# A change to a kernel

A Trainium2 kernel in Tile for eight cores. Each change is traced through the code before it is run; then its result is given, and at the end why.

## The inputs

From the reference program:

~~~python
kernel_name = 'mk_adj_resnorm_d2_adj_256_572df4'
def setup_float32(seed: int = 0):
    np.random.seed(seed)
    _w = jnp.asarray
    def _rec_inputs():
        import jax
        import jax.numpy as jnp
        _gk = jax.random.key(0)
        x = -0.0002928 + 1 * jax.random.normal(jax.random.fold_in(_gk, 1), (16, 1024, 256), jnp.float32)
        _a = jax.random.bernoulli(jax.random.fold_in(_gk, 2), 0.015625, (1024, 1024))
        _a = jnp.logical_or(_a, jnp.swapaxes(_a, -1, -2))
        _a = jnp.logical_or(_a, jnp.eye(1024, dtype=bool))
        _af = _a.astype(jnp.float32)
        _af = _af * jax.random.uniform(jax.random.fold_in(_gk, 3), (1024, 1024), jnp.float32, 0.05, 5.06092)
        adj = _af
        return x, adj
    x, adj = _rec_inputs()
    def _L0_gnn_setup():
        import jax, jax.numpy as jnp
        import numpy as np
        HEADS = 4
        key = jax.random.key(0)
        k1, k2, k3 = jax.random.split(key, 3)
        B, N, C = (16, 1024, 256)
        x = jax.random.normal(k1, (B, N, C), dtype=jnp.float32)
        para = jnp.ones((1, C, 32, 32), dtype=jnp.float32)
        adj = jax.random.normal(k2, (N, N), dtype=jnp.float32)
        kv_w = jax.random.normal(k3, (C, 2 * C), dtype=jnp.float32) * 0.02
        return {'x': x, 'para': para, 'adj': adj, 'kv_w': kv_w}
    _L0_gnn_all = _L0_gnn_setup()
    _L0_gnn_in = {k: v for k, v in _L0_gnn_all.items() if k in ('para', 'kv_w', )}
    del _L0_gnn_all
    def _L1_gnn_setup():
        import jax, jax.numpy as jnp
        import numpy as np
        N = 6890
        B = 32
        IN_DIM = 256
        HID_DIM = 128
        def _make_adj(key):
            a = jax.random.uniform(key, (N, N), dtype=jnp.float32)
            a = (a < 0.001).astype(jnp.float32)
            a = jnp.maximum(a, a.T)
            deg = jnp.sum(a, axis=1, keepdims=True)
            return a / jnp.maximum(deg, 1.0)
        def _graph_conv(x, adj, w_loop, w_neigh, b):
            loop = jnp.einsum('bnd,dh->bnh', x, w_loop)
            neigh = jnp.einsum('nm,bmh->bnh', adj, jnp.einsum('bnd,dh->bnh', x, w_neigh))
            return loop + neigh + b
        key = jax.random.key(0)
        k = jax.random.split(key, 8)
        s1 = 1.0 / np.sqrt(IN_DIM)
        s2 = 1.0 / np.sqrt(HID_DIM)
        return {'x': jax.random.normal(k[0], (B, N, IN_DIM), dtype=jnp.float32), 'adj': _make_adj(k[1]), 'w1_loop': jax.random.normal(k[2], (IN_DIM, HID_DIM), dtype=jnp.float32) * s1, 'w1_neigh': jax.random.normal(k[3], (IN_DIM, HID_DIM), dtype=jnp.float32) * s1, 'b1': jnp.zeros((HID_DIM,), dtype=jnp.float32), 'w2_loop': jax.random.normal(k[4], (HID_DIM, IN_DIM), dtype=jnp.float32) * s2, 'w2_neigh': jax.random.normal(k[5], (HID_DIM, IN_DIM), dtype=jnp.float32) * s2, 'b2': jnp.zeros((IN_DIM,), dtype=jnp.float32)}
    _L1_gnn_all = _L1_gnn_setup()
    _L1_gnn_in = {k: v for k, v in _L1_gnn_all.items() if k in ('w1_loop', 'w1_neigh', 'b1', 'w2_loop', 'w2_neigh', 'b2', )}
    del _L1_gnn_all
    return {
        "x": x,
        "adj": adj,
        "L0_gnn_para": _L0_gnn_in["para"],
        "L0_gnn_kv_w": _L0_gnn_in["kv_w"],
        "L1_gnn_w1_loop": _L1_gnn_in["w1_loop"],
        "L1_gnn_w1_neigh": _L1_gnn_in["w1_neigh"],
        "L1_gnn_b1": _L1_gnn_in["b1"],
        "L1_gnn_w2_loop": _L1_gnn_in["w2_loop"],
        "L1_gnn_w2_neigh": _L1_gnn_in["w2_neigh"],
        "L1_gnn_b2": _L1_gnn_in["b2"],
    }
def setup_inputs():
    return {k: jnp.asarray(v).astype(jnp.bfloat16) for k, v in setup_float32(0).items()}
~~~

## The kernel

This version passes the check below.

~~~python
import concourse.bass as bass
import concourse.tile as tile
from concourse import mybir
from concourse.libnrt import (
    PhysicalAddress,
    get_dma_mask_from_physical,
    logical_to_physical_core_id,
)
from concourse.masks import make_identity
_N_CORES = 8
F32 = mybir.dt.float32
BF16 = mybir.dt.bfloat16
F16 = mybir.dt.float16
ACT = mybir.ActivationFunctionType
ALU = mybir.AluOpType
NB = 2
N = 1024
C = 256
REC_LO = 1e-30
REC_HI = 1e26
def input_shard_spec():
    return {"x": (("core_a", "core_b", "hbm"), None, None)}
class Background:
    def __init__(self):
        self.gens = []
        self.ready = {}
        self.t = 0.0
        self.hold = None
    def push(self, gen):
        self.gens.append(gen)
        self.ready[id(gen)] = self.t
    def _advance(self, gen):
        try:
            kind, ns = next(gen)
        except StopIteration:
            self.gens.remove(gen)
            self.hold = None
            return
        if kind != "gap":
            self.t += ns
        self.hold = gen if kind == "hold" else None
        self.ready[id(gen)] = self.t + (ns if kind == "gap" else 0)
    def fill(self, until):
        while self.t < until:
            gen = self.hold or next((g for g in self.gens if self.ready[id(g)] <= self.t), None)
            if gen is None:
                return
            self._advance(gen)
    def finish(self, gen):
        while gen in self.gens:
            ready = [g for g in self.gens if self.ready[id(g)] <= self.t]
            if self.hold:
                self._advance(self.hold)
            elif gen in ready:
                self._advance(gen)
            elif ready:
                self._advance(ready[0])
            else:
                self.t = min(self.ready[id(g)] for g in self.gens)
    def flush(self):
        while self.gens:
            self.finish(self.gens[0])
def kernel(tc: tile.TileContext, ins: dict, outs: list) -> None:
    nc = tc.nc
    x, adj = ins["x"], ins["adj"]
    out = outs[0]
    kscale = (1.0 + 1e-06) / (8.0 + 1e-06)
    from contextlib import ExitStack
    with ExitStack() as ctx:
        const = ctx.enter_context(tc.sbuf_pool(name="const", bufs=1))
        keep = ctx.enter_context(tc.sbuf_pool(name="keep", bufs=1))
        psum = ctx.enter_context(tc.psum_pool(name="psum", bufs=3))
        ctx.enter_context(tc.manual_schedule(engines={mybir.EngineType.PE}))
        bg = Background()
        pid = nc.sync.partition_id()
        nc.scalar.preload_act_table(ACT.Exp)
        xT = [keep.tile([128, 2, N], BF16, name=f"xT{b}") for b in range(NB)]
        x_nat = [keep.tile([128, 8, C], BF16, name=f"xn{b}") for b in range(NB)]
        adj_n = keep.tile([128, 8, N], BF16, name="adj_n")
        adjT = keep.tile([128, 8, N], BF16, name="adjT")
        para = const.tile([128, 2, N], BF16, name="para")
        kvw = const.tile([128, 2, 2 * C], BF16, name="kvw")
        w1n = const.tile([128, 2, 128], BF16, name="w1n")
        w1l = const.tile([128, 2, 128], BF16, name="w1l")
        w2n = const.tile([128, C], BF16, name="w2n")
        w2l = const.tile([128, C], BF16, name="w2l")
        b1b = const.tile([128, 1], BF16, name="b1b")
        b1 = const.tile([128, 1], F32, name="b1")
        b2p = const.tile([128, C], BF16, name="b2p")
        ones = const.tile([128, 128], BF16, name="ones")
        ident = const.tile([128, 128], BF16, name="ident")
        mhalf = const.tile([128, 8], F32, name="mhalf")
        adj_v = adj[:, :].rearrange("(t p) m -> p t m", p=128)
        nc.sync.dma_start_transpose(out=xT[0][:], in_=x[0])
        nc.sync.dma_start(out=kvw[:], in_=ins["L0_gnn_kv_w"][:, :].rearrange("(k p) m -> p k m", p=128))
        for t in range(0, 8, 4):
            nc.sync.dma_start(out=adj_n[:, t:t + 4, 0:512], in_=adj_v[:, t:t + 4, 0:512])
        nc.sync.dma_start(out=x_nat[0][:], in_=x[0].rearrange("(t p) c -> p t c", p=128))
        pv_ = ins["L0_gnn_para"][:, :, :, :].rearrange("a (k p) h w -> p (a k) (h w)", p=128)
        nc.sync.dma_start(out=para[:], in_=pv_)
        nc.sync.dma_start(out=adj_n[:, :, 512:1024], in_=adj_v[:, :, 512:1024])
        nc.sync.dma_start_transpose(out=xT[1][:], in_=x[1])
        nc.sync.dma_start(out=x_nat[1][:], in_=x[1].rearrange("(t p) c -> p t c", p=128))
        nc.vector.memset(ones[:], 1.0)
        nc.gpsimd.memset(mhalf[:], -0.5)
        make_identity(nc, ident[:])
        nc.sync.dma_start(out=w1n[:], in_=ins["L1_gnn_w1_neigh"][:, :].rearrange("(k p) m -> p k m", p=128))
        nc.sync.dma_start(out=w1l[:], in_=ins["L1_gnn_w1_loop"][:, :].rearrange("(k p) m -> p k m", p=128))
        nc.sync.dma_start(out=w2n[:], in_=ins["L1_gnn_w2_neigh"][:, :])
        nc.sync.dma_start(out=w2l[:], in_=ins["L1_gnn_w2_loop"][:, :])
        nc.sync.dma_start(out=b1b[:], in_=ins["L1_gnn_b1"][:].unsqueeze(1))
        nc.gpsimd.memset(b2p[:], 0.0)
        nc.sync.dma_start(out=b2p[0:1, :], in_=ins["L1_gnn_b2"][:].unsqueeze(0))
        nc.gpsimd.tensor_copy(out=b1[:], in_=b1b[:])
        nc.sync.dma_start_transpose(out=adjT[:], in_=adj[:, :])
        c_bc = [keep.tile([128, 512 if b == 0 else N], F32, name=f"cbc{b}") for b in range(NB)]
        nbias = [keep.tile([128, 8], F32, name=f"nb{b}") for b in range(NB)]
        kT = [keep.tile([128, 2, N], BF16, name=f"kT{b}") for b in range(NB)]
        qT = [keep.tile([128, 2, N], BF16, name=f"qT{b}") for b in range(NB)]
        vA = [keep.tile([128, 8, 4, 65], BF16, name=f"vA{b}") for b in range(NB)]
        recs = [keep.tile([128, 8, 4], F32, name=f"recs{b}") for b in range(NB)]
        for b in range(NB):
            nc.gpsimd.memset(vA[b][:, :, :, 64:65], 1.0)
        ph = ctx.enter_context(tc.sbuf_pool(name="ph", bufs=2))
        wgp = ctx.enter_context(tc.sbuf_pool(name="wgp", bufs=9))
        pp = ctx.enter_context(tc.sbuf_pool(name="pp", bufs=17))
        l1 = ctx.enter_context(tc.sbuf_pool(name="l1", bufs=1))
        stage = nc.dram_tensor("stage", [8, NB, N * C], BF16)
        def wtile(shape, dt=F32):
            return psum.tile(shape, dt, tag="w", name="w", bufs=2)
        def stile(shape):
            return psum.tile(shape, F32, tag="s", name="s")
        def evac(eng, out, in_):
            if eng == "a":
                nc.scalar.activation(out=out, in_=in_, func=ACT.Copy)
            else:
                nc.vector.tensor_copy(out=out, in_=in_)
        cps = {}
        def nb_part(b):
            w2 = wtile([128, 8])
            for t in range(8):
                for k in range(2):
                    nc.tensor.matmul(w2[:, t:t + 1], lhsT=xT[b][:, k, t * 128:(t + 1) * 128], rhs=ones[:, 0:1],
                                     start=(k == 0), stop=(k == 1))
            nc.vector.tensor_scalar(out=nbias[b][:], in0=w2[:], scalar1=-1.0 / 512.0, scalar2=None, op0=ALU.mult)
        def c_part(b, h, w):
            for k in range(2):
                nc.tensor.matmul(w, lhsT=ones[:], rhs=xT[b][:, k, h * 512:(h + 1) * 512], start=(k == 0), stop=(k == 1))
        def cstats(b):
            nb_part(b)
            yield "pe", 500
            for h in range(2):
                w = wtile([128, 512])
                c_part(b, h, w[:])
                nc.vector.tensor_copy(out=c_bc[b][:, h * 512:(h + 1) * 512], in_=w[:])
                yield "pe", 525
        def k_part(b, kc, h, w):
            for k in range(2):
                nc.tensor.matmul(w, lhsT=kvw[:, k, kc * 128:(kc + 1) * 128], rhs=xT[b][:, k, h * 512:(h + 1) * 512],
                                 start=(k == 0), stop=(k == 1))
        def v_part(b, t, w):
            for k in range(2):
                nc.tensor.matmul(w, lhsT=xT[b][:, k, t * 128:(t + 1) * 128], rhs=kvw[:, k, C:2 * C],
                                 start=(k == 0), stop=(k == 1))
        def v_evac(b, t0, t1_, w, eng):
            evac(eng, vA[b][:, t0:t1_, :, 0:64], w.rearrange("p t (h d) -> p t h d", h=4))
        def kproj(b):
            for kc in range(2):
                for h in range(2):
                    w = wtile([128, 512])
                    k_part(b, kc, h, w[:])
                    evac("v", kT[b][:, kc, h * 512:(h + 1) * 512], w[:])
                    yield "pe", 525
        def vproj(b):
            for g in range(4):
                w = wtile([128, 2, C])
                for j in range(2):
                    v_part(b, g * 2 + j, w[:, j, :])
                v_evac(b, g * 2, g * 2 + 2, w[:], "v")
                yield "pe", 525
        wg = {}
        def wg_unit(b, h, u, sub_eng):
            th = ph.tile([128, 2, 512], F16, name="th", bufs=3)
            if h is None:
                nc.scalar.activation(out=th[:].rearrange("p a m -> p (a m)"), in_=c_bc[b][:], func=ACT.Tanh,
                                     bias=nbias[b][:, u:u + 1], scale=1.0 / 512.0)
                aj = adj_n[:, u, :].rearrange("p (a m) -> p a m", a=2)
            else:
                src = cps[b][:, 0:512] if h == 0 else c_bc[b][:]
                for j in range(2):
                    nc.scalar.activation(out=th[:, j, :], in_=src, func=ACT.Tanh,
                                         bias=nbias[b][:, 2 * u + j:2 * u + j + 1], scale=1.0 / 512.0)
                aj = adj_n[:, 2 * u:2 * u + 2, h * 512:(h + 1) * 512]
            thi = th[:].bitcast(mybir.dt.uint16)
            nc.vector.tensor_scalar(out=thi, in0=thi, scalar1=0x7FFF, scalar2=None, op0=ALU.bitwise_and)
            if sub_eng == "p":
                nc.gpsimd.tensor_scalar(out=th[:], in0=th[:], scalar1=1.0, scalar2=-1.0, op0=ALU.mult, op1=ALU.add)
            else:
                nc.vector.tensor_scalar(out=th[:], in0=th[:], scalar1=1.0, scalar2=None, op0=ALU.subtract)
            g = wgp.tile([128, 2, 512], BF16, name="wgt")
            nc.vector.tensor_tensor(out=g[:], in0=th[:], in1=aj, op=ALU.mult)
            for j in range(2):
                if h is None:
                    wg[b, j, u] = g[:, j, :]
                else:
                    wg[b, h, 2 * u + j] = g[:, j, :]
        def wg_units(b, h, sub_eng):
            for u in range(8 if h is None else 4):
                wg_unit(b, h, u, sub_eng)
                act(1100)
                yield "gap", 1500
        def g_evac(b, h, ct, w):
            tmp = ph.tile([128, 512], BF16, name="gtmp", bufs=1)
            nc.vector.tensor_tensor(out=tmp[:], in0=w, in1=para[:, ct, h * 512:(h + 1) * 512], op=ALU.mult)
            nc.vector.tensor_scalar(out=qT[b][:, ct, h * 512:(h + 1) * 512], in0=tmp[:], scalar1=-1.0, scalar2=0.0,
                                    op0=ALU.mult, op1=ALU.max)
        def gpart(b, h):
            for ct in range(2):
                w = wtile([128, 512])
                for t in range(8):
                    nc.tensor.matmul(w[:], lhsT=x_nat[b][:, t, ct * 128:(ct + 1) * 128], rhs=wg[b, h, t],
                                     start=(t == 0), stop=(t == 7))
                    if t % 2:
                        yield "hold", 525
                g_evac(b, h, ct, w[:])
            for t in range(8):
                wg.pop((b, h, t))
            flags.add(("g", b, h))
        def chain(*gens):
            for g in gens:
                yield from g
        flags = set()
        def after(f0, f1, gen):
            while f0 not in flags or f1 not in flags:
                yield "gap", 300
            yield from gen
        pre = {}
        Pt = {}
        sched = {"act": 0.0, "done": []}
        def act(ns):
            sched["act"] = max(sched["act"], bg.t) + ns
        def step(b, h, pr, mt):
            s = stile([128, 2, 512])
            for i in range(2):
                nc.tensor.matmul(s[:, i, :], lhsT=kT[b][i * 64:(i + 1) * 64, pr, mt * 128:(mt + 1) * 128],
                                 rhs=qT[b][i * 64:(i + 1) * 64, pr, h * 512:(h + 1) * 512], start=True, stop=True)
            p = pp.tile([128, 2, 512], BF16, name="p")
            nc.scalar.activation(out=p[:], in_=s[:], func=ACT.Exp, scale=float(kscale))
            Pt[b, h, pr, mt] = p
            if len(sched["done"]) >= 3:
                bg.t = max(bg.t, sched["done"][-3])
            bg.t += 263 if mt % 2 == 0 else 480
            sched["act"] = max(sched["act"], bg.t + 150) + 904
            sched["done"].append(sched["act"])
        def pre_tile(b, h):
            if (b, h) not in pre:
                pre[b, h] = l1.tile([128, 4, C], BF16, name="pre", bufs=2)
            return pre[b, h]
        def pv_norm(b, h, pr, i, w, j0, j1):
            rec = recs[b][:, (h * 2 + pr) * 2 + i, j0:j1]
            nc.vector.reciprocal(out=rec, in_=w[:, j0:j1, 64])
            c0 = pr * 128 + i * 64
            nc.vector.tensor_tensor(out=pre_tile(b, h)[:, j0:j1, c0:c0 + 64], in0=w[:, j0:j1, 0:64],
                                    in1=rec.unsqueeze(2).to_broadcast([128, j1 - j0, 64]), op=ALU.mult)
        def pv(b, h, pr):
            yield "gap", 1300
            ps = [Pt.pop((b, h, pr, mt)) for mt in range(8)]
            for i in range(2):
                w = wtile([128, 4, 65])
                for j in range(4):
                    for mt in range(8):
                        nc.tensor.matmul(w[:, j, :], lhsT=ps[mt][:, i, j * 128:(j + 1) * 128],
                                         rhs=vA[b][:, mt, pr * 2 + i, :], start=(mt == 0), stop=(mt == 7))
                    yield "hold", 290
                pv_norm(b, h, pr, i, w, 0, 4)
            flags.add(("pv", b, h, pr))
        def ln_stats(src, j0, j1, eps, mv, rs):
            n = j1 - j0
            st = l1.tile([128, 4, 6], F32, name="st", bufs=4)
            ve = l1.tile([128, 4], F32, name="ve", bufs=4)
            for j in range(n):
                nc.vector.bn_stats(out=st[:, j, :], in_=src[:, j, :])
            for j in range(n):
                nc.vector.bn_aggr(out=mv[:, j0 + j, :], in_=st[:, j, :])
            nc.vector.tensor_scalar(out=ve[:, 0:n], in0=mv[:, j0:j1, 1], scalar1=float(eps), scalar2=None, op0=ALU.add)
            nc.gpsimd.tensor_tensor(out=rs[:, j0:j1], in0=ve[:, 0:n], in1=mhalf[:, 0:n], op=ALU.pow)
        y3 = {}
        t1 = {}
        yT = {}
        hT = {}
        uT = {}
        def l1_tiles(b):
            if b not in yT:
                yT[b] = l1.tile([128, 2, N], BF16, name="yT", bufs=2)
                t1[b] = l1.tile([128, 8, 128], BF16, name="t1", bufs=2)
                hT[b] = l1.tile([128, N], BF16, name="h1T", bufs=2)
                uT[b] = l1.tile([128, N], BF16, name="uT", bufs=2)
                for h in range(2):
                    y3[b, h] = l1.tile([128, 4, C], BF16, name="y3", bufs=4)
        def front_stats(b, h, tail):
            p = pre_tile(b, h)
            mv = l1.tile([128, 4, 2], F32, name="mva", bufs=4)
            rs = l1.tile([128, 4], F32, name="rsa", bufs=4)
            add_eng = nc.vector if tail else nc.gpsimd
            step_ = 2 if tail else 4
            for j0 in range(0, 4, step_):
                j1 = j0 + step_
                add_eng.tensor_tensor(out=p[:, j0:j1, :], in0=p[:, j0:j1, :], in1=x_nat[b][:, h * 4 + j0:h * 4 + j1, :],
                                      op=ALU.add)
                ln_stats(p[:, j0:j1, :], j0, j1, 1e-5, mv, rs)
            return p, mv, rs
        def l1_front(b, h, tail=False):
            l1_tiles(b)
            step_ = 2 if tail else 4
            yield "gap", 1000
            cb = guard_count(b, h)
            p, mv, rs = front_stats(b, h, tail)
            yield "gap", 1500
            ci = guard_flag(cb)
            yield "gap", 5000
            fallback(b, h, ci, p, mv, rs)
            ys = {}
            for j0 in range(0, 4, step_):
                y = l1.tile([128, step_, C], BF16, name="y%d" % step_, bufs=2 if tail else 1)
                for j in range(step_):
                    nc.vector.tensor_scalar(out=y[:, j, :], in0=p[:, j0 + j, :], scalar1=mv[:, j0 + j, 0:1],
                                            scalar2=rs[:, j0 + j:j0 + j + 1], op0=ALU.subtract, op1=ALU.mult)
                ys[j0] = y
            yield "gap", 2000
            for j0 in range(0, 4, step_):
                j1 = j0 + step_
                y = ys[j0]
                w = wtile([128, 2, step_ * 128], BF16)
                for ct in range(2):
                    for j in range(step_):
                        nc.tensor.transpose(w[:, ct, j * 128:(j + 1) * 128], y[:, j, ct * 128:(ct + 1) * 128], ident[:])
                n0 = (h * 4 + j0) * 128
                evac("a" if tail else "v", yT[b][:, :, n0:n0 + step_ * 128], w[:])
                nc.gpsimd.tensor_scalar(out=y3[b, h][:, j0:j1, :], in0=y[:], scalar1=3.0, scalar2=0.0, op0=ALU.mult, op1=ALU.add)
                yield "pe", 150 * step_
            yield "gap", 1500
            for j0 in range(0, 4, step_):
                j1 = j0 + step_
                w = wtile([128, step_, 128])
                for j in range(step_):
                    t = h * 4 + j0 + j
                    for k in range(2):
                        nc.tensor.matmul(w[:, j, :], lhsT=yT[b][:, k, t * 128:(t + 1) * 128], rhs=w1n[:, k, :],
                                         start=(k == 0), stop=(k == 1))
                evac("v", t1[b][:, h * 4 + j0:h * 4 + j1, :], w[:])
                yield "pe", 150 * step_
            flags.add(("front", b, h))
            yield "gap", 1300
        def h1_a(b, h, w):
            for mt in range(4):
                nc.tensor.matmul(w, lhsT=t1[b][:, mt, :], rhs=adjT[:, mt, h * 512:(h + 1) * 512],
                                 start=(mt == 0), stop=False)
                yield "hold", 263
            if h == 0:
                for k in range(2):
                    nc.tensor.matmul(w, lhsT=w1l[:, k, :], rhs=yT[b][:, k, 0:512], start=False, stop=False)
                yield "hold", 525
        def h1_b(b, h, w):
            if h == 1:
                for k in range(2):
                    nc.tensor.matmul(w, lhsT=w1l[:, k, :], rhs=yT[b][:, k, 512:1024], start=False, stop=False)
                yield "hold", 525
            for mt in range(4, 8):
                nc.tensor.matmul(w, lhsT=t1[b][:, mt, :], rhs=adjT[:, mt, h * 512:(h + 1) * 512],
                                 start=False, stop=(mt == 7))
                yield "hold", 263
        def h1_relu(b, h, w, eng):
            sl = slice(h * 512, (h + 1) * 512)
            if eng == "a":
                nc.scalar.activation(out=hT[b][:, sl], in_=w, func=ACT.Relu, bias=b1[:, 0:1])
            else:
                nc.vector.tensor_scalar(out=hT[b][:, sl], in0=w, scalar1=b1[:, 0:1], scalar2=0.0, op0=ALU.add, op1=ALU.max)
        hn = {}
        def h1_tr(b, h, eng):
            if b not in hn:
                hn[b] = l1.tile([128, 8, 128], BF16, name="h1n", bufs=2)
            wt = wtile([128, 4, 128], BF16)
            for j in range(4):
                t = h * 4 + j
                nc.tensor.transpose(wt[:, j, :], hT[b][:, t * 128:(t + 1) * 128], ident[:])
            evac(eng, hn[b][:, h * 4:(h + 1) * 4, :], wt[:])
            yield "pe", 280
        def u_part(b, h, eng):
            w = wtile([128, 512])
            for mt in range(8):
                nc.tensor.matmul(w[:], lhsT=hn[b][:, mt, :], rhs=adjT[:, mt, h * 512:(h + 1) * 512],
                                 start=(mt == 0), stop=(mt == 7))
                yield "hold", 263
            evac(eng, uT[b][:, h * 512:(h + 1) * 512], w[:])
        def l1_mid(b):
            for h in range(2):
                w = wtile([128, 512])
                yield from h1_a(b, h, w[:])
                yield from h1_b(b, h, w[:])
                h1_relu(b, h, w[:], "v")
            yield "gap", 1300
            for h in range(2):
                yield from h1_tr(b, h, "v")
            yield "gap", 1300
            for h in range(2):
                yield from u_part(b, h, "v")
        zt = {}
        def z_pre(b, t, w):
            nc.tensor.matmul(w, lhsT=ones[:], rhs=b2p[:].unsqueeze(1).to_broadcast([128, 2, C]), start=True, stop=False)
            for j in range(2):
                nc.tensor.matmul(w[:, j, :], lhsT=hT[b][:, (t + j) * 128:(t + j + 1) * 128], rhs=w2l[:], start=False, stop=False)
        def l1_back(b, t, w, tail=False):
            for j in range(2):
                nc.tensor.matmul(w[:, j, :], lhsT=uT[b][:, (t + j) * 128:(t + j + 1) * 128], rhs=w2n[:], start=False,
                                 stop=(j == 1))
            r = l1.tile([128, 2, C], F32, name="r", bufs=3)
            nc.vector.scalar_tensor_tensor(out=r[:], in0=w, scalar=0.0, in1=y3[b, t // 4][:, t % 4:t % 4 + 2, :],
                                           op0=ALU.max, op1=ALU.add)
            mv = l1.tile([128, 2, 2], F32, name="mvb", bufs=4)
            rs = l1.tile([128, 2], F32, name="rsb", bufs=4)
            ln_stats(r[:], 0, 2, 4e-5, mv, rs)
            o = l1.tile([128, 2, C], BF16, name="o", bufs=4)
            if tail:
                nm = l1.tile([128, 2], F32, name="nm", bufs=4)
                nc.vector.scalar_tensor_tensor(out=nm[:], in0=mv[:, :, 0], scalar=-1.0, in1=rs[:], op0=ALU.mult, op1=ALU.mult)
            for j in range(2):
                if tail:
                    nc.scalar.activation(out=o[:, j, :], in_=r[:, j, :], func=ACT.Identity, scale=rs[:, j:j + 1],
                                         bias=nm[:, j:j + 1])
                else:
                    nc.vector.tensor_scalar(out=o[:, j, :], in0=r[:, j, :], scalar1=mv[:, j, 0:1], scalar2=rs[:, j:j + 1],
                                            op0=ALU.subtract, op1=ALU.mult)
            send(b, t, 2, o)
        def guard_count(b, h):
            ok = l1.tile([128, 16], BF16, name="ok", bufs=2)
            ok2 = l1.tile([128, 16], BF16, name="ok2", bufs=2)
            cnt = l1.tile([128, 1], F32, name="cnt", bufs=2)
            cb = l1.tile([128, 1], BF16, name="cb", bufs=2)
            rv = recs[b][:, h * 4:(h + 1) * 4, :].rearrange("p a c -> p (a c)")
            nc.vector.tensor_scalar(out=ok[:], in0=rv, scalar1=REC_LO, scalar2=None, op0=ALU.is_ge)
            nc.vector.scalar_tensor_tensor(out=ok2[:], in0=rv, scalar=REC_HI, in1=ok[:], op0=ALU.is_le, op1=ALU.mult)
            nc.vector.tensor_reduce(out=cnt[:], in_=ok2[:], op=ALU.add, axis=mybir.AxisListType.X)
            nc.vector.tensor_copy(out=cb[:], in_=cnt[:])
            return cb
        def guard_flag(cb):
            ci = l1.tile([128, 1], mybir.dt.int32, name="ci", bufs=2)
            w = wtile([128, 1])
            nc.tensor.matmul(w[:], lhsT=ones[:], rhs=cb[:], start=True, stop=True)
            nc.vector.tensor_copy(out=ci[:], in_=w[:])
            return ci
        def fallback(b, h, ci, p, mv, rs):
            ET = mybir.EngineType
            val = nc.values_load(ci[0:1, 0:1], engines=[ET.PE, ET.Activation, ET.DVE, ET.Pool, ET.SP])
            q_ = qT[b][:].rearrange("p a n -> p (a n)")
            k_ = kT[b][:].rearrange("p a n -> p (a n)")
            v_ = vA[b][:].rearrange("p t a d -> p t (a d)")
            p_ = p[:].rearrange("p t c -> p (t c)")
            with tc.If(val < 128 * 16):
                with tc.For_i(0, 8) as it:
                    j, pr = it // 2, it % 2
                    fq = l1.tile([128, 128], BF16, name="fq", bufs=1)
                    fk = l1.tile([128, N], BF16, name="fk", bufs=1)
                    fv = l1.tile([128, 8, 130], BF16, name="fv", bufs=1)
                    nc.vector.tensor_copy(out=fq[:], in_=q_[:, bass.ds(pr * N + j * 128 + h * 512, 128)])
                    nc.vector.tensor_copy(out=fk[:], in_=k_[:, bass.ds(pr * N, N)])
                    nc.vector.tensor_copy(out=fv[:], in_=v_[:, :, bass.ds(pr * 130, 130)])
                    for i in range(2):
                        s = stile([128, N])
                        for hh in range(2):
                            nc.tensor.matmul(s[:, hh * 512:(hh + 1) * 512],
                                             lhsT=fq[i * 64:(i + 1) * 64, :],
                                             rhs=fk[i * 64:(i + 1) * 64, hh * 512:(hh + 1) * 512],
                                             start=True, stop=True)
                        mx = l1.tile([128, 1], F32, name="fmx", bufs=1)
                        nc.vector.tensor_reduce(out=mx[:], in_=s[:], op=ALU.max, axis=mybir.AxisListType.X)
                        nc.vector.tensor_scalar(out=mx[:], in0=mx[:], scalar1=-float(kscale), scalar2=None, op0=ALU.mult)
                        scr = l1.tile([128, 2 * N], BF16, name="scr", bufs=1)
                        fe, ft = scr[:, 0:N], scr[:, N:2 * N].rearrange("p (t c) -> p t c", t=8)
                        den = l1.tile([128, 1], F32, name="fden", bufs=1)
                        nc.scalar.activation(out=fe, in_=s[:], func=ACT.Exp, scale=float(kscale), bias=mx[:, 0:1],
                                             accum_out=den[:])
                        nc.vector.reciprocal(out=den[:], in_=den[:])
                        wt = wtile([128, 8, 128], BF16)
                        for mt in range(8):
                            nc.tensor.transpose(wt[:, mt, :], fe[:, mt * 128:(mt + 1) * 128], ident[:])
                        nc.vector.tensor_copy(out=ft, in_=wt[:])
                        wo = wtile([128, 64])
                        for mt in range(8):
                            nc.tensor.matmul(wo[:], lhsT=ft[:, mt, :], rhs=fv[:, mt, i * 65:i * 65 + 64],
                                             start=(mt == 0), stop=(mt == 7))
                        nc.vector.tensor_scalar(out=p_[:, bass.ds(j * C + pr * 128 + i * 64, 64)], in0=wo[:],
                                                scalar1=den[:, 0:1], scalar2=None, op0=ALU.mult)
                nc.vector.tensor_tensor(out=p[:], in0=p[:], in1=x_nat[b][:, h * 4:(h + 1) * 4, :], op=ALU.add)
                ln_stats(p[:], 0, 4, 1e-5, mv, rs)
        def l1_rest(b):
            yield from l1_mid(b)
            for t in range(0, 8, 2):
                w = wtile([128, 2, C])
                z_pre(b, t, w[:])
                yield "hold", 525
                l1_back(b, t, w[:])
                yield "pe", 263
        cc = ctx.enter_context(tc.collective(replica_groups=[list(range(8))], shared_outs=[stage[:]], sems=8))
        state = {"entered": False, "n": 0}
        def send(b, t0, nt, o):
            sem = cc.sems[state["n"]]
            state["n"] += 1
            lo, hi = t0 * 128, (t0 + nt) * 128
            sv = stage[:, b, lo * C:hi * C]
            ov = out[:, :, :].rearrange("(r b) n c -> b r n c", b=2)[b]
            nc.sync.dma_start(out=ov[0, lo:hi].rearrange("(t p) c -> p t c", p=128), in_=o[:])
            for arm in tc.SwitchCoreId([mybir.EngineType.Pool], n=256):
                par = arm.node_id_4 & 1
                rank = arm.logical % 8
                base = arm.logical % 128 - rank
                root = logical_to_physical_core_id(base, par, trn_type="TRN2")
                if rank == 0:
                    if not state["entered"]:
                        cc.wait_entry_barrier(synchronizes=[stage[:]])
                    total = 0
                    for r in range(1, 8):
                        ps = logical_to_physical_core_id(base + r, par, trn_type="TRN2")
                        total += get_dma_mask_from_physical(ps, root).bit_count()
                    cc.wait_inc(sem, total, acquire=[sv])
                else:
                    pa = PhysicalAddress.from_phys(root, node_id=arm.node_id_4)
                    cc.remote_dma(sv[rank].rearrange("(t p c) -> p t c", p=128, c=C), o[:], remote_sem=sem,
                                  pid=pa.pnc, routing_id=pa.rid,
                                  dma_engine_mask=get_dma_mask_from_physical(arm.pa.phys, root))
            state["entered"] = True
            with tc.If(pid == 0):
                nc.sync.dma_start(out=ov[1:8, lo:hi].rearrange("r (p f) c -> p r (f c)", p=128),
                                  in_=sv[1:8].rearrange("r (p f) -> p r f", p=128))
        def drain(g):
            for _ in g:
                pass
        junk = const.tile([128, 512], BF16, name="junk")
        nc.vector.memset(junk[:], 1.0)
        wm = stile([128, N])
        def warm(n):
            for _ in range(n):
                nc.tensor.matmul(wm[:, 0:256], lhsT=junk[:, 0:128], rhs=junk[:, 0:256], start=True, stop=True)
        warm(15)
        wc = stile([128, N])
        cps[0] = wc
        c_part(0, 0, wc[:, 0:512])
        nb_part(0)
        c_part(0, 1, wc[:, 512:1024])
        warm(4)
        nc.vector.tensor_copy(out=c_bc[0][:], in_=wc[:, 512:1024])
        wk = [None, None]
        for kc in range(2):
            wk[kc] = stile([128, N])
            for h in range(2):
                k_part(0, kc, h, wk[kc][:, h * 512:(h + 1) * 512])
        for u in range(4):
            wg_unit(0, 0, u, "v")
        for kc in range(2):
            evac("a", kT[0][:, kc, :], wk[kc][:])
        wgs = [wtile([128, 512]) for _ in range(2)]
        wv = [None, None]
        for u in range(4):
            for t in (2 * u, 2 * u + 1):
                for ct in range(2):
                    nc.tensor.matmul(wgs[ct][:], lhsT=x_nat[0][:, t, ct * 128:(ct + 1) * 128], rhs=wg[0, 0, t],
                                     start=(t == 0), stop=(t == 7))
            if u == 3:
                break
            if u >= 1:
                wv[u - 1] = stile([128, 4, C])
                for j in range(4):
                    v_part(0, (u - 1) * 4 + j, wv[u - 1][:, j, :])
        for ct in range(2):
            g_evac(0, 0, ct, wgs[ct][:])
        for g in range(2):
            v_evac(0, g * 4, g * 4 + 4, wv[g][:], "a")
        gA = chain(wg_units(0, 1, "v"), gpart(0, 1))
        gB = chain(cstats(1), wg_units(1, None, "p"), gpart(1, 0))
        gB2 = chain(kproj(1), vproj(1))
        gC = after(("g", 1, 0), ("g", 1, 0), gpart(1, 1))
        bg.push(gA)
        bg.push(gB)
        bg.push(gB2)
        need = {(0, 1, 0): [gA], (1, 0, 0): [gB, gB2], (1, 1, 0): [gC]}
        order = [(b, h, pr) for b in range(NB) for h in range(2) for pr in range(2)]
        last = order[-1]
        for (b, h, pr) in order:
            for g in need.get((b, h, pr), []):
                bg.finish(g)
            for mt in range(8):
                step(b, h, pr, mt)
                if mt % 2:
                    bg.fill(max(sched["done"][-2], bg.t + 1500))
            if (b, h, pr) != last:
                bg.push(pv(b, h, pr))
            if pr == 1 and (b, h) != (1, 1):
                bg.push(after(("pv", b, h, 0), ("pv", b, h, 1), l1_front(b, h)))
            if (b, h, pr) == (0, 1, 1):
                bg.push(gC)
                bg.push(after(("front", 0, 0), ("front", 0, 1), l1_rest(0)))
        bg.flush()
        b, h, pr = last
        ps = [Pt.pop((b, h, pr, mt)) for mt in range(8)]
        wl = [wtile([128, 4, 65]) for _ in range(2)]
        for mt in range(8):
            for i in range(2):
                for j in range(4):
                    nc.tensor.matmul(wl[i][:, j, :], lhsT=ps[mt][:, i, j * 128:(j + 1) * 128],
                                     rhs=vA[b][:, mt, pr * 2 + i, :], start=(mt == 0 and j == 0), stop=(mt == 7 and j == 3))
        for j0 in (0, 2):
            for i in range(2):
                pv_norm(b, h, pr, i, wl[i], j0, j0 + 2)
        wh = stile([128, N])
        for h in range(2):
            drain(h1_a(1, h, wh[:, h * 512:(h + 1) * 512]))
        drain(l1_front(1, 1, tail=True))
        for h in range(2):
            drain(h1_b(1, h, wh[:, h * 512:(h + 1) * 512]))
            h1_relu(1, h, wh[:, h * 512:(h + 1) * 512], "va"[h])
        drain(h1_tr(1, 0, "v"))
        drain(h1_tr(1, 1, "a"))
        drain(u_part(1, 0, "a"))
        drain(u_part(1, 1, "a"))
        zs = [stile([128, 4, C]) for _ in range(2)]
        for t in range(0, 8, 2):
            z_pre(1, t, zs[t // 4][:, t % 4:t % 4 + 2, :])
        for t in range(0, 8, 2):
            l1_back(1, t, zs[t // 4][:, t % 4:t % 4 + 2, :], tail=True)
~~~

## The check

Each version is built for the chip and then run in the instruction-level simulator with its race detector on. The run must end, and the outputs must be finite and agree with the reference within bounds. A version can fail by a data race, a semaphore race, a deadlock, NaN or inf, wrong values, a read of memory that it has not written, or a refusal by the build. The simulator fills memory that was never written with NaN and refuses most reads of bytes that still belong to an earlier tile. Tile gives a tile its slot at its first write; tiles of one tag take their slots in the order in which the code first writes them, while other ready work may be reordered; a deadlock over slots is found when the kernel is built. The race detector takes semaphore waits and drains, with what follows from them, as order. Queue order serves between TensorE's matmuls and transposes, except in the row-tile case below; on another engine it does not order a compute instruction's write after an earlier compute instruction's read, whatever the distance. It also counts as data races, when nothing orders them, two engines on one PSUM bank and 32-partition quadrant, reads included; two matmuls from different row tiles of one tiling mode into one bank and quadrant; and two Pool instructions in which different Q7 cores both read or both write the same 16 partitions, the cores being counted from each operand's start partition. A wait on an engine's compute instruction covers its earlier compute instructions. Most reads of SBUF or PSUM bytes last written under another tensor's name are refused, padding included.

## Change 1, to the kernel above

~~~diff
--- before.py
+++ after.py
@@ -26,8 +26,8 @@
         self.ready = {}
         self.t = 0.0
         self.hold = None
-    def push(self, gen):
-        self.gens.append(gen)
+    def push(self, gen, first=False):
+        self.gens.insert(0 if first else len(self.gens), gen)
         self.ready[id(gen)] = self.t
     def _advance(self, gen):
         try:
@@ -59,7 +59,11 @@
                 self.t = min(self.ready[id(g)] for g in self.gens)
     def flush(self):
         while self.gens:
-            self.finish(self.gens[0])
+            gen = self.hold or next((g for g in self.gens if self.ready[id(g)] <= self.t), None)
+            if gen is None:
+                self.t = min(self.ready[id(g)] for g in self.gens)
+            else:
+                self._advance(gen)
 def kernel(tc: tile.TileContext, ins: dict, outs: list) -> None:
     nc = tc.nc
     x, adj = ins["x"], ins["adj"]
@@ -301,11 +305,10 @@
             p = pre_tile(b, h)
             mv = l1.tile([128, 4, 2], F32, name="mva", bufs=4)
             rs = l1.tile([128, 4], F32, name="rsa", bufs=4)
-            add_eng = nc.vector if tail else nc.gpsimd
             step_ = 2 if tail else 4
             for j0 in range(0, 4, step_):
                 j1 = j0 + step_
-                add_eng.tensor_tensor(out=p[:, j0:j1, :], in0=p[:, j0:j1, :], in1=x_nat[b][:, h * 4 + j0:h * 4 + j1, :],
+                nc.vector.tensor_tensor(out=p[:, j0:j1, :], in0=p[:, j0:j1, :], in1=x_nat[b][:, h * 4 + j0:h * 4 + j1, :],
                                       op=ALU.add)
                 ln_stats(p[:, j0:j1, :], j0, j1, 1e-5, mv, rs)
             return p, mv, rs
@@ -315,9 +318,9 @@
             yield "gap", 1000
             cb = guard_count(b, h)
             p, mv, rs = front_stats(b, h, tail)
-            yield "gap", 1500
+            yield "gap", 1000
             ci = guard_flag(cb)
-            yield "gap", 5000
+            yield "gap", 2500
             fallback(b, h, ci, p, mv, rs)
             ys = {}
             for j0 in range(0, 4, step_):
@@ -326,7 +329,7 @@
                     nc.vector.tensor_scalar(out=y[:, j, :], in0=p[:, j0 + j, :], scalar1=mv[:, j0 + j, 0:1],
                                             scalar2=rs[:, j0 + j:j0 + j + 1], op0=ALU.subtract, op1=ALU.mult)
                 ys[j0] = y
-            yield "gap", 2000
+            yield "gap", 1400
             for j0 in range(0, 4, step_):
                 j1 = j0 + step_
                 y = ys[j0]
@@ -338,7 +341,7 @@
                 evac("a" if tail else "v", yT[b][:, :, n0:n0 + step_ * 128], w[:])
                 nc.gpsimd.tensor_scalar(out=y3[b, h][:, j0:j1, :], in0=y[:], scalar1=3.0, scalar2=0.0, op0=ALU.mult, op1=ALU.add)
                 yield "pe", 150 * step_
-            yield "gap", 1500
+            yield "gap", 1000
             for j0 in range(0, 4, step_):
                 j1 = j0 + step_
                 w = wtile([128, step_, 128])
@@ -350,7 +353,7 @@
                 evac("v", t1[b][:, h * 4 + j0:h * 4 + j1, :], w[:])
                 yield "pe", 150 * step_
             flags.add(("front", b, h))
-            yield "gap", 1300
+            yield "gap", 1000
         def h1_a(b, h, w):
             for mt in range(4):
                 nc.tensor.matmul(w, lhsT=t1[b][:, mt, :], rhs=adjT[:, mt, h * 512:(h + 1) * 512],
@@ -581,6 +584,7 @@
         bg.push(gA)
         bg.push(gB)
         bg.push(gB2)
+        bg.push(gC)
         need = {(0, 1, 0): [gA], (1, 0, 0): [gB, gB2], (1, 1, 0): [gC]}
         order = [(b, h, pr) for b in range(NB) for h in range(2) for pr in range(2)]
         last = order[-1]
@@ -592,37 +596,52 @@
                 if mt % 2:
                     bg.fill(max(sched["done"][-2], bg.t + 1500))
             if (b, h, pr) != last:
-                bg.push(pv(b, h, pr))
+                bg.push(pv(b, h, pr), first=True)
             if pr == 1 and (b, h) != (1, 1):
                 bg.push(after(("pv", b, h, 0), ("pv", b, h, 1), l1_front(b, h)))
             if (b, h, pr) == (0, 1, 1):
-                bg.push(gC)
                 bg.push(after(("front", 0, 0), ("front", 0, 1), l1_rest(0)))
+        def last_pv():
+            b, h, pr = last
+            yield "gap", 700
+            ps = [Pt.pop((b, h, pr, mt)) for mt in range(8)]
+            wl = stile([128, 2, 512])
+            wl = [wl[:, i, 0:260].rearrange("p (t d) -> p t d", d=65) for i in range(2)]
+            for mt in range(8):
+                for i in range(2):
+                    for j in range(4):
+                        nc.tensor.matmul(wl[i][:, j, :], lhsT=ps[mt][:, i, j * 128:(j + 1) * 128],
+                                         rhs=vA[b][:, mt, pr * 2 + i, :], start=(mt == 0 and j == 0),
+                                         stop=(mt == 7 and j == 3))
+                yield "pe", 290
+            for j0 in (0, 2):
+                for i in range(2):
+                    pv_norm(b, h, pr, i, wl[i], j0, j0 + 2)
+            flags.add(("pv", b, h, pr))
+        def tail():
+            wh = stile([128, N])
+            for h in range(2):
+                yield from h1_a(1, h, wh[:, h * 512:(h + 1) * 512])
+            while ("front", 1, 1) not in flags:
+                yield "gap", 200
+            yield "gap", 600
+            for h in range(2):
+                yield from h1_b(1, h, wh[:, h * 512:(h + 1) * 512])
+                h1_relu(1, h, wh[:, h * 512:(h + 1) * 512], "va"[h])
+            yield "gap", 400
+            for h in range(2):
+                yield from h1_tr(1, h, "va"[h])
+            yield "gap", 600
+            zs = [stile([128, 4, C]) for _ in range(2)]
+            for h in range(2):
+                yield from u_part(1, h, "a")
+                for t in range(h * 4, h * 4 + 4, 2):
+                    z_pre(1, t, zs[t // 4][:, t % 4:t % 4 + 2, :])
+                yield "pe", 1050
+            for t in range(0, 8, 2):
+                l1_back(1, t, zs[t // 4][:, t % 4:t % 4 + 2, :], tail=True)
+                yield "pe", 263
+        bg.push(after(("front", 1, 0), ("front", 1, 0), tail()), first=True)
+        bg.push(after(("pv", 1, 1, 0), ("pv", 1, 1, 1), l1_front(1, 1, tail=True)), first=True)
+        bg.push(last_pv(), first=True)
         bg.flush()
-        b, h, pr = last
-        ps = [Pt.pop((b, h, pr, mt)) for mt in range(8)]
-        wl = [wtile([128, 4, 65]) for _ in range(2)]
-        for mt in range(8):
-            for i in range(2):
-                for j in range(4):
-                    nc.tensor.matmul(wl[i][:, j, :], lhsT=ps[mt][:, i, j * 128:(j + 1) * 128],
-                                     rhs=vA[b][:, mt, pr * 2 + i, :], start=(mt == 0 and j == 0), stop=(mt == 7 and j == 3))
-        for j0 in (0, 2):
-            for i in range(2):
-                pv_norm(b, h, pr, i, wl[i], j0, j0 + 2)
-        wh = stile([128, N])
-        for h in range(2):
-            drain(h1_a(1, h, wh[:, h * 512:(h + 1) * 512]))
-        drain(l1_front(1, 1, tail=True))
-        for h in range(2):
-            drain(h1_b(1, h, wh[:, h * 512:(h + 1) * 512]))
-            h1_relu(1, h, wh[:, h * 512:(h + 1) * 512], "va"[h])
-        drain(h1_tr(1, 0, "v"))
-        drain(h1_tr(1, 1, "a"))
-        drain(u_part(1, 0, "a"))
-        drain(u_part(1, 1, "a"))
-        zs = [stile([128, 4, C]) for _ in range(2)]
-        for t in range(0, 8, 2):
-            z_pre(1, t, zs[t // 4][:, t % 4:t % 4 + 2, :])
-        for t in range(0, 8, 2):
-            l1_back(1, t, zs[t // 4][:, t % 4:t % 4 + 2, :], tail=True)
~~~

### Trace

1. Hunks in order.
   - `push` gains `first`; `flush` changes from draining `gens[0]` to picking the first ready generator.
   - `front_stats`: the add on `pre` moves from Pool to DVE in non-tail fronts.
   - `l1_front`: gaps shrink (1500 to 1000, 5000 to 2500, 2000 to 1400, 1500 to 1000, 1300 to 1000).
   - `bg.push(gC)` moves to the start.
   - `pv` generators go to the head of the list.
   - The tail becomes three generators: `last_pv` (one `s` tile instead of two `w` tiles), the front (1,1), and `tail` (`wh` and `zs`, tag `s`).
   - No pool size or SBUF tag changes.

2. PSUM slots: tag `s` is 3 x 2 banks and tag `w` is 2 x 1 bank, 8 banks in all. PE order is the traced order (`manual_schedule`), so a slot freed only by work behind a later PE instruction would be a deadlock.

3. Can `flush` spin for ever? With nothing ready, `self.t = min(...)` makes one generator ready. A polling `after` moves its own ready time 300 ahead, so the others get their turn. `last_pv` sets ("pv",1,1,1), front (1,1) sets ("front",1,1), and `tail` proceeds. The dependencies have no cycle. `finish` with gC polling also advances time.

4. Can two generators hold `w` tiles while a third wants one? `gpart`, `pv`, `h1_a`, `u_part` and the `z_pre` part yield "hold" while a `w` tile is open. `_advance` keeps `self.hold` on that generator, and `flush` now honours `self.hold or next(...)`. Every "pe" or "gap" comes after the evacuation of any `w` tile. `last_pv` yields "pe" with an open tile, but that tile is tag `s`.

5. Tag `s` in the tail. No `step` is traced any more. `wl` is held through 8 trips, and `wh` may start once front (1,0) is done. If a fallback is traced while one of them is held, its two `s = stile([128, N])` tiles take the other two slots. `wh` ends at `h1_relu`, before either `zs` tile is written. Then `zs[0]` and `zs[1]` take two slots with `wl` released by `pv_norm`. No shortage.

6. `wl` layout: `wl[:, i, 0:260]` is 4 x 65 fp32 in bank i of the tile, 1040 of 2048 bytes. `start=(mt == 0 and j == 0)` clears that bank's bits once; j=1..3 at mt=0 then overwrite, and mt=1..7 add. Other generators interleaving at "pe" write other tiles, hence other banks. The Trainium skill (PSUM page) gives the clear as one bank x the written quadrants, so bank 0's start does not touch bank 1. `zs`: each `z_pre` covers one whole bank ([128,2,256] fp32) with one start. `wh`: one bank per h, one start each. All correct.

7. Tag `pre` has 2 buffers and four tiles. pre(1,0) is first written by `pv(1,0,0)`, needing pre(0,0) released by front (0,0)'s `y` writes. If `pv` at the head were traced before them, both `w` slots would sit behind `pv_norm`, and `guard_flag`'s `w` would wait for ever. Does the clock allow it? Number the blocks 0 to 7. Each offers 4 fills of at least 1500 ns.
   - Block 0: the `act(1100)` calls stretch it; gA, cstats and gB2 complete.
   - Block 1: `pv` 2320, then most of gpart(1,0)'s 4200.
   - Block 2: `pv` 2320, the rest of gB, then about 3200 of gC.
   - Block 3: gC's last 1000 or so, then front (0,0) needs gaps 1000+1000+2500 with a `pv` of 2320 possibly between. Its `y` is traced near the end of block 3.
   `pv(1,0,0)` is pushed only after block 4 and first writes pre(1,0) in block 5. About one block of margin remains.

8. pre(1,1): first written by `pv(1,1,0)` in block 7. front (0,1) can start in block 4 after `pv(0,1,1)`, so its `y` comes at the end of block 4 or early in block 5. About two blocks of margin. `last_pv` uses the same pre(1,1) tile even if it runs ahead of a leftover `pv(1,1,0)`.

9. Tag `p` has 17 buffers: block n+2's mt=1 needs block n's tile 0. With three `s` slots, `pv(n)` must be traced before mt=4 of block n+2. `pv` at the head can be delayed only by a hold. The longest is `l1_mid`'s h1 part: 2 x (1052+525+1052) = 5258. Worst case for `pv(1,0,1)`, with its own gap of 1300: 1300 + 5258 + 2320 = 8878 of fill, that is 6000 in block 6 and 2878 in block 7, within the fills after mt=1 and mt=3 (3000). It ends before mt=4. The hold probably begins already in block 5, which helps. Tight, but it closes.

10. Tag `wgt` has 9 buffers: 4 + 4 + 8 tiles. The b=1 tiles need those of (0,0) and (0,1) released; the latter come from gA, ahead of gB's `gpart` in the list. gC reads `wg[1, 1, t]` only after flag ("g",1,0), which follows all eight units. gC earlier only releases them sooner. `qT[1]` is a kept tile with its own half per h.

11. Tag `y4` (1 buffer): front (0,0) stands ahead of front (0,1) and is about a block earlier; its transposes are traced before the next `y` write. `y2` has 2 buffers for 2 tiles. `yT`, `t1`, `h1T`, `uT`, `h1n` have 2 each for two batches; `y3` has 4 for 4.

12. Reads against writers in `tail`: `h1_a(1, ...)` reads `t1[1]` 0..3 and `yT[1]` 0:512, both written by front (1,0), which the `after` awaits. `h1_b` reads the rest after ("front",1,1). `u_part` reads `hn[1]` after both `h1_tr`. `z_pre` reads `hT[1]` after both relus; `l1_back` reads `uT[1]` after both `u_part` calls. `guard_count(1,1)` reads `recs` columns written by both pvs, whose flags are set after `pv_norm`.

13. DVE add: bf16 SBUF operands, in place with an identical pattern, legal; Tile generates the waits. The gap changes alter only trace order. Does the shorter 2500 before `values_load` expose a stale `ci`? No, that dependency is a tracked one.

14. Collective: `send` still runs 4 + 4 = 8 times for `sems=8`. Sem indices follow trace order, identical on every core. The Pool arms of rank 0 wait only on the remote ranks, which wait for nothing from it beyond the entry barrier.

15. Weighing: no fault is certain. The riskiest new access is the head-of-list `pv` writing a recycled `pre` tile and recycling `p`. The lines that close it are `bg.fill(max(sched["done"][-2], bg.t + 1500))`, which gives front (0,0) time to trace its `y` a block earlier, and the order of the pushes. A slot deadlock is the remaining possibility. A pass is the forecast.

Verdict before the run: it passes the check (chance of passing: 80 in 100).

### Result

The version deadlocked.

~~~text
concourse.bass_interp.DeadlockException: Deadlock detected!
Tile pre_1088 (needed by I-1089, InstTensorTensor from kernel.py::267) is waiting for a slot of tag 'pre' (without tag= or offset=, a tile's tag is its name) of pool 'l1' (bufs=2); all of that tag's slots are held by pre_551, pre_858.
Tile w_1136 (needed by I-1137, InstMatmult from kernel.py::451) is waiting for a slot of tag 'w' (without tag= or offset=, a tile's tag is its name) of pool 'psum' (bufs=2); all of that tag's slots are held by w_1054, w_1090.
If the tiles on a line above must be live at the same time, raise bufs= for their tag or give some of them another tag.
Core 0, ins I-1138, InstTensorCopy from kernel.py::452 deadlocked waiting for instruction I-1137, InstMatmult from kernel.py::451 to complete in instruction I-1138
Core 0, ins I-1163, InstMatmult from kernel.py::249 deadlocked waiting for instruction I-1137, InstMatmult from kernel.py::451 to start in instruction I-1163
Core 0, ins I-1164, InstMatmult from kernel.py::249 deadlocked waiting for instruction I-1163, InstMatmult from kernel.py::249 to start in instruction I-1164
Core 0, ins I-1166, InstActivation from kernel.py::252 deadlocked waiting for instruction I-1164, InstMatmult from kernel.py::249 to complete in instruction I-1166
Core 0, ins I-1166, InstActivation from kernel.py::252 deadlocked waiting for instruction I-1163, InstMatmult from kernel.py::249 to complete in instruction I-1166
Core 0, ins I-1168, InstMatmult from kernel.py::249 deadlocked waiting for instruction I-1164, InstMatmult from kernel.py::249 to start in instruction I-1168
Core 0, ins I-1171, InstActivation from kernel.py::252 deadlocked waiting for instruction I-1168, InstMatmult 
~~~

## Trying a fix

Step 7 named this: pv(1,0,0) is traced first, its w_1054 and w_1090 waiting on pre_1088; w_1136, line 451's `guard_flag` of front (0,0), stands before the `y` reads that free pre_551. Its margin was wrong. Finishing front (0,h) before pushing pv(1,h,0) guarantees the order.

~~~diff
--- before.py
+++ after.py
@@ -589,4 +589,5 @@
         order = [(b, h, pr) for b in range(NB) for h in range(2) for pr in range(2)]
         last = order[-1]
+        fronts = {}
         for (b, h, pr) in order:
             for g in need.get((b, h, pr), []):
@@ -596,8 +597,11 @@
                 if mt % 2:
                     bg.fill(max(sched["done"][-2], bg.t + 1500))
+            if b == 1 and pr == 0:
+                bg.finish(fronts[0, h])
             if (b, h, pr) != last:
                 bg.push(pv(b, h, pr), first=True)
             if pr == 1 and (b, h) != (1, 1):
-                bg.push(after(("pv", b, h, 0), ("pv", b, h, 1), l1_front(b, h)))
+                fronts[b, h] = after(("pv", b, h, 0), ("pv", b, h, 1), l1_front(b, h))
+                bg.push(fronts[b, h])
             if (b, h, pr) == (0, 1, 1):
                 bg.push(after(("front", 0, 0), ("front", 0, 1), l1_rest(0)))
~~~

Both recycled `pre` tiles are now first written only after the front that frees a slot has been traced whole, whatever the clock says. No step is traced inside `finish`, so the 17 `p` buffers gain no pressure there, and no memory is added. The remaining risks are later ones the first deadlock hid: `y4` with one buffer when front (0,1) runs close behind front (0,0), and the interleaved tail. Both appear to close. Chance of passing: 80 in 100.

The patched version passed the check.

The pass confirms that tracing front (0,h) before `pv(1,h,0)` closes the slot circle; the patched version was not run on a chip. It cures the fault and keeps the early gC and head-of-list `pv`. `bg.finish` also forces the front's transposes and `t1` matmuls first, more than the `y` writes require, so some freedom to overlap is given up. A flag set after the `y` writes would be a narrower place to stop. Neither `finish` was tested alone.

## Why change 1 failed

PE keeps its traced order and a slot goes to a tile at its first write, so whatever frees a slot must not stand behind a PE instruction that waits for that slot. `manual_schedule` and the statement of the check give this rule. Before the change every push appended, and gC came only after block 3, so front (0,0) stood ahead of gC and of `pv(1,0,0)` in the list.

On a chip. The build stops while the instructions are being ordered, so no program exists and nothing reaches a chip.

The trace in hindsight. Step 7's "Its `y` is traced near the end of block 3" and "About one block of margin remains" rested on an estimate, not on a run of the clock. It put "most of gpart(1,0)'s 4200" in block 1, but gB first passes `cstats` (500 + 2 x 525 = 1550) and eight `yield "gap", 1500`, so `gpart(1,0)` cannot start before 13550 on the clock. That number alone does not exclude block 1, because `step` advances the clock too.

Block 0 was said to absorb gA, `cstats` and gB2, 4200 + 1550 + 4200 = 9950, against a nominal fill of 6000. How far the `act(1100)` calls stretch that was asserted, not worked out. Nor was "4 fills of at least 1500 ns" a guarantee, since `fill` returns at once when no generator is ready. Work ahead of the front by the end of block 3 is 9950 + 4200 + 4200 + three `pv` of 2320 = 25310, against 24000 for sixteen unstretched fills of 1500. The exact stretched clock was not worked out here either.

Step 15 named `bg.fill(...)` as the closing line, yet it enforces no order between front and `pv`. The margin of step 8 and the "about a block earlier" of step 11 rest on the same estimate. Step 9's "can be delayed only by a hold" leaves out that `bg.finish` advances its own generator ahead of a ready `pv`, though the pass shows that the `p` slots closed in the patched version. Step 2's rule was right and should have decided how much proof step 7 needed. Step 14 has the Pool arms of rank 0 wait on the remote ranks, but `cc.wait_inc` only declares that the semaphore will gain the count and holds no engine; it is the later read of `stage`, the copy issued by `nc.sync`, that waits for it. This played no part in the deadlock.

To carry over. When a change gives some generators priority over others that release their pool slots, look for a line that forces the releasing trace to come first. A modelled clock is such a guarantee only if every gap and every competing generator is simulated or safely bounded.
